# Moving the variance-product step of the PNA layer from GpSimd to the Vector engine, with a semaphore for the handover

A Trainium2 kernel in raw Bass, reviewed for correctness before it was run.

## The reference

~~~python
import numpy as np
import jax
import jax.numpy as jnp
def _softmax(x, axis=-1):
    return jax.nn.softmax(x, axis=axis)
def _gelu(x):
    return jax.nn.gelu(x, approximate=True)
def _silu(x):
    return jax.nn.silu(x)
def _sigmoid(x):
    return jax.nn.sigmoid(x)
def _layernorm(x, axis=-1, eps=1e-05):
    m = jnp.mean(x, axis=axis, keepdims=True)
    v = jnp.var(x, axis=axis, keepdims=True)
    return (x - m) / jnp.sqrt(v + eps)
def _scatter_add(tgt, idx, src, axis=0):
    return tgt.at[idx].add(src)
def _segment_sum(src, seg, n):
    return jax.ops.segment_sum(src, seg, n)
kernel_name = 'mk_adj_resnorm_d4_adj_r2_f97d93'
def setup_inputs(seed: int=0):
    np.random.seed(seed)
    _w = jnp.asarray
    def _rec_inputs():
        import jax
        import jax.numpy as jnp
        _gk = jax.random.key(seed)
        x = -0.003407 + 1.001 * jax.random.normal(jax.random.fold_in(_gk, 1), (64, 128, 64), jnp.float32)
        _a = jax.random.bernoulli(jax.random.fold_in(_gk, 2), 0.015625, (64, 128, 128))
        _a = jnp.logical_or(_a, jnp.swapaxes(_a, -1, -2))
        _a = jnp.logical_or(_a, jnp.eye(128, dtype=bool))
        _af = _a.astype(jnp.float32)
        adj = _af
        _nm = jnp.ones((64, 128), dtype=bool)
        nodemask = _nm
        return (x, adj, nodemask)
    x, adj, nodemask = _rec_inputs()
    def _L0_gnn_setup():
        import jax, jax.numpy as jnp
        import numpy as np
        B, N, DIN, DOUT = (8, 128, 64, 64)
        AVG_D_LOG = 4.86
        EPS = 1e-05
        NEG_BIG = 1000000000.0
        N_AGG, N_SCALE = (4, 3)
        def _pna_forward(x, adj, W_pre, b_pre, W_post, b_post):
            n = adj.shape[1]
            h_i = jnp.broadcast_to(x[:, :, None, :], (x.shape[0], n, n, x.shape[-1]))
            h_j = jnp.broadcast_to(x[:, None, :, :], (x.shape[0], n, n, x.shape[-1]))
            h_cat = jnp.concatenate([h_i, h_j], axis=-1)
            h_mod = jnp.einsum('bnme,ed->bnmd', h_cat, W_pre) + b_pre
            deg = adj.sum(-1)
            deg_safe = jnp.maximum(deg, 1.0)[..., None]
            mask = (adj > 0)[..., None]
            s1 = jnp.einsum('bnm,bnmd->bnd', adj, h_mod)
            mean = s1 / deg_safe
            s2 = jnp.einsum('bnm,bnmd->bnd', adj, h_mod * h_mod)
            var = jax.nn.relu(s2 / deg_safe - mean * mean)
            std = jnp.sqrt(var + EPS)
            mx = jnp.max(jnp.where(mask, h_mod, -NEG_BIG), axis=2)
            mn = jnp.min(jnp.where(mask, h_mod, NEG_BIG), axis=2)
            m = jnp.concatenate([mean, mx, mn, std], axis=-1)
            log_deg = jnp.log(deg + 1.0)[..., None]
            amp = m * (log_deg / AVG_D_LOG)
            att = m * (AVG_D_LOG / jnp.maximum(log_deg, EPS))
            m_all = jnp.concatenate([m, amp, att], axis=-1)
            m_cat = jnp.concatenate([x, m_all], axis=-1)
            return jnp.einsum('bne,ed->bnd', m_cat, W_post) + b_post
        key = jax.random.key(seed)
        k1, k2, k3, k4, k5, k6 = jax.random.split(key, 6)
        inp = jax.random.normal(k1, (B, N, DIN), dtype=jnp.float32)
        adj = jax.random.randint(k2, (B, N, N), 0, 2).astype(jnp.float32)
        W_pre = jax.random.normal(k3, (2 * DIN, DIN), dtype=jnp.float32) / np.sqrt(2 * DIN)
        b_pre = jnp.zeros((DIN,), dtype=jnp.float32)
        post_in = (N_AGG * N_SCALE + 1) * DIN
        W_post = jax.random.normal(k4, (post_in, DOUT), dtype=jnp.float32) / np.sqrt(post_in)
        b_post = jnp.zeros((DOUT,), dtype=jnp.float32)
        return {'input': inp, 'adj': adj, 'W_pre': W_pre, 'b_pre': b_pre, 'W_post': W_post, 'b_post': b_post}
    _L0_gnn_all = _L0_gnn_setup()
    _L0_gnn_in = {k: v for k, v in _L0_gnn_all.items() if k in ('W_pre', 'b_pre', 'W_post', 'b_post')}
    del _L0_gnn_all
    def _L1_gnn_setup():
        import jax, jax.numpy as jnp
        import numpy as np
        B, L, F = (8, 2048, 64)
        key = jax.random.key(seed)
        k1, k2, k3, k4 = jax.random.split(key, 4)
        text = jax.random.normal(k1, (B, L, F), dtype=jnp.float32)
        adj = jax.random.uniform(k2, (B, L, L), dtype=jnp.float32)
        weight = jax.random.normal(k3, (F, F), dtype=jnp.float32) * (1.0 / np.sqrt(F))
        bias = jax.random.normal(k4, (F,), dtype=jnp.float32) * 0.01
        return {'text': text, 'adj': adj, 'weight': weight, 'bias': bias}
    _L1_gnn_all = _L1_gnn_setup()
    _L1_gnn_in = {k: v for k, v in _L1_gnn_all.items() if k in ('weight', 'bias')}
    del _L1_gnn_all
    def _L2_gnn_setup():
        import jax, jax.numpy as jnp
        import numpy as np
        TAUS = [0.25, 0.5, 0.75]
        QWEIGHTS = [0.25, 0.5, 0.25]
        T_THRESH = 10
        K_DIL = 2
        EPS_GIN = 0.0
        def _dilate_adj(adj, mask):
            B, N, _ = adj.shape
            eye = jnp.eye(N, dtype=bool)
            adj_ = jnp.where(eye[None], 1.0, adj)
            nb = (adj_ > 0) & (~eye)[None]
            m = nb.sum(-1)
            rank = jnp.cumsum(nb, axis=-1) - 1
            skip = jnp.where(m > T_THRESH, (m + K_DIL - 1) // K_DIL, 1)
            do_dil = (skip > 1) & mask
            removed = nb & do_dil[..., None] & ((rank + 1) % skip[..., None] == 0)
            rem = removed | jnp.swapaxes(removed, 1, 2)
            return jnp.where(rem, 0.0, adj_)
        def _weighted_nanquantile_agg(x, valid):
            B, N, C = x.shape
            big = jnp.finfo(x.dtype).max / 4
            vals = jnp.where(valid[..., None], x[:, None, :, :], big)
            sv = jnp.sort(vals, axis=2)
            m = valid.sum(-1)
            mf = m.astype(x.dtype)
            def gather(idx):
                idxb = jnp.broadcast_to(idx[:, :, None, None], (B, N, 1, C))
                return jnp.take_along_axis(sv, idxb, axis=2)[:, :, 0, :]
            agg = jnp.zeros_like(x)
            for tau, wt in zip(TAUS, QWEIGHTS):
                pos = jnp.clip(tau * (mf - 1.0), 0.0)
                lo = jnp.floor(pos).astype(jnp.int32)
                hi = jnp.ceil(pos).astype(jnp.int32)
                frac = (pos - lo.astype(x.dtype))[..., None]
                q = gather(lo) * (1.0 - frac) + gather(hi) * frac
                agg = agg + wt * q
            return jnp.where((m > 0)[..., None], agg, 0.0)
        key = jax.random.key(seed)
        k0, k1, k2, k3 = jax.random.split(key, 4)
        B, N, C, H, CO = (4, 256, 64, 128, 64)
        x = jax.random.normal(k0, (B, N, C), dtype=jnp.float32)
        u = jax.random.uniform(k1, (B, N, N))
        a = (u < 0.03).astype(jnp.float32)
        adj = jnp.maximum(a, jnp.swapaxes(a, 1, 2))
        mask = jnp.broadcast_to(jnp.arange(N) < N - 32, (B, N))
        W1 = jax.random.normal(k2, (C, H), dtype=jnp.float32) * (1.0 / np.sqrt(C))
        b1 = jnp.zeros((H,), dtype=jnp.float32)
        W2 = jax.random.normal(k3, (H, CO), dtype=jnp.float32) * (1.0 / np.sqrt(H))
        b2 = jnp.zeros((CO,), dtype=jnp.float32)
        return {'x': x, 'adj': adj, 'mask': mask, 'W1': W1, 'b1': b1, 'W2': W2, 'b2': b2}
    _L2_gnn_all = _L2_gnn_setup()
    _L2_gnn_in = {k: v for k, v in _L2_gnn_all.items() if k in ('W1', 'b1', 'W2', 'b2')}
    del _L2_gnn_all
    def _L3_gnn_setup():
        import jax, jax.numpy as jnp
        import numpy as np
        key = jax.random.key(seed)
        k1, k2 = jax.random.split(key)
        B, N, D = (16, 1024, 64)
        nodes = jax.random.normal(k1, (B, N, D), dtype=jnp.float32)
        edges = jax.random.uniform(k2, (B, N, N), dtype=jnp.float32)
        return {'nodes': nodes, 'edges': edges}
    _L3_gnn_all = _L3_gnn_setup()
    _L3_gnn_in = {k: v for k, v in _L3_gnn_all.items() if k in ()}
    del _L3_gnn_all
    return {'x': x, 'adj': adj, 'nodemask': nodemask, 'L0_gnn_W_pre': _L0_gnn_in['W_pre'], 'L0_gnn_b_pre': _L0_gnn_in['b_pre'], 'L0_gnn_W_post': _L0_gnn_in['W_post'], 'L0_gnn_b_post': _L0_gnn_in['b_post'], 'L1_gnn_weight': _L1_gnn_in['weight'], 'L1_gnn_bias': _L1_gnn_in['bias'], 'L2_gnn_W1': _L2_gnn_in['W1'], 'L2_gnn_b1': _L2_gnn_in['b1'], 'L2_gnn_W2': _L2_gnn_in['W2'], 'L2_gnn_b2': _L2_gnn_in['b2']}
def reference(x, adj, nodemask, L0_gnn_W_pre, L0_gnn_b_pre, L0_gnn_W_post, L0_gnn_b_post, L1_gnn_weight, L1_gnn_bias, L2_gnn_W1, L2_gnn_b1, L2_gnn_W2, L2_gnn_b2):
    import jax
    import jax.numpy as jnp
    def _L0_gnn_ref(input, adj, W_pre, b_pre, W_post, b_post):
        import jax, jax.numpy as jnp
        import numpy as np
        B, N, DIN, DOUT = (8, 128, 64, 64)
        AVG_D_LOG = 4.86
        EPS = 1e-05
        NEG_BIG = 1000000000.0
        N_AGG, N_SCALE = (4, 3)
        def _pna_forward(x, adj, W_pre, b_pre, W_post, b_post):
            n = adj.shape[1]
            h_i = jnp.broadcast_to(x[:, :, None, :], (x.shape[0], n, n, x.shape[-1]))
            h_j = jnp.broadcast_to(x[:, None, :, :], (x.shape[0], n, n, x.shape[-1]))
            h_cat = jnp.concatenate([h_i, h_j], axis=-1)
            h_mod = jnp.einsum('bnme,ed->bnmd', h_cat, W_pre) + b_pre
            deg = adj.sum(-1)
            deg_safe = jnp.maximum(deg, 1.0)[..., None]
            mask = (adj > 0)[..., None]
            s1 = jnp.einsum('bnm,bnmd->bnd', adj, h_mod)
            mean = s1 / deg_safe
            s2 = jnp.einsum('bnm,bnmd->bnd', adj, h_mod * h_mod)
            var = jax.nn.relu(s2 / deg_safe - mean * mean)
            std = jnp.sqrt(var + EPS)
            mx = jnp.max(jnp.where(mask, h_mod, -NEG_BIG), axis=2)
            mn = jnp.min(jnp.where(mask, h_mod, NEG_BIG), axis=2)
            m = jnp.concatenate([mean, mx, mn, std], axis=-1)
            log_deg = jnp.log(deg + 1.0)[..., None]
            amp = m * (log_deg / AVG_D_LOG)
            att = m * (AVG_D_LOG / jnp.maximum(log_deg, EPS))
            m_all = jnp.concatenate([m, amp, att], axis=-1)
            m_cat = jnp.concatenate([x, m_all], axis=-1)
            return jnp.einsum('bne,ed->bnd', m_cat, W_post) + b_post
        return _pna_forward(input, adj, W_pre, b_pre, W_post, b_post)
    def _L1_gnn_ref(text, adj, weight, bias):
        import jax, jax.numpy as jnp
        import numpy as np
        B, L, F = (8, 2048, 64)
        hidden = jnp.einsum('blf,fo->blo', text, weight)
        out = jnp.einsum('bij,bjo->bio', adj, hidden)
        return out + bias
    def _L2_gnn_ref(x, adj, mask, W1, b1, W2, b2):
        import jax, jax.numpy as jnp
        import numpy as np
        TAUS = [0.25, 0.5, 0.75]
        QWEIGHTS = [0.25, 0.5, 0.25]
        T_THRESH = 10
        K_DIL = 2
        EPS_GIN = 0.0
        def _dilate_adj(adj, mask):
            B, N, _ = adj.shape
            eye = jnp.eye(N, dtype=bool)
            adj_ = jnp.where(eye[None], 1.0, adj)
            nb = (adj_ > 0) & (~eye)[None]
            m = nb.sum(-1)
            rank = jnp.cumsum(nb, axis=-1) - 1
            skip = jnp.where(m > T_THRESH, (m + K_DIL - 1) // K_DIL, 1)
            do_dil = (skip > 1) & mask
            removed = nb & do_dil[..., None] & ((rank + 1) % skip[..., None] == 0)
            rem = removed | jnp.swapaxes(removed, 1, 2)
            return jnp.where(rem, 0.0, adj_)
        def _weighted_nanquantile_agg(x, valid):
            B, N, C = x.shape
            big = jnp.finfo(x.dtype).max / 4
            vals = jnp.where(valid[..., None], x[:, None, :, :], big)
            sv = jnp.sort(vals, axis=2)
            m = valid.sum(-1)
            mf = m.astype(x.dtype)
            def gather(idx):
                idxb = jnp.broadcast_to(idx[:, :, None, None], (B, N, 1, C))
                return jnp.take_along_axis(sv, idxb, axis=2)[:, :, 0, :]
            agg = jnp.zeros_like(x)
            for tau, wt in zip(TAUS, QWEIGHTS):
                pos = jnp.clip(tau * (mf - 1.0), 0.0)
                lo = jnp.floor(pos).astype(jnp.int32)
                hi = jnp.ceil(pos).astype(jnp.int32)
                frac = (pos - lo.astype(x.dtype))[..., None]
                q = gather(lo) * (1.0 - frac) + gather(hi) * frac
                agg = agg + wt * q
            return jnp.where((m > 0)[..., None], agg, 0.0)
        dtp = x.dtype
        adj_d = _dilate_adj(adj, mask)
        agg = _weighted_nanquantile_agg(x, adj_d > 0)
        out = (1.0 + EPS_GIN) * x + agg
        h = jax.nn.relu(jnp.einsum('bnc,ch->bnh', out, W1) + b1)
        y = jnp.einsum('bnh,ho->bno', h, W2) + b2
        return y * mask[..., None].astype(dtp)
    def _L3_gnn_ref(nodes, edges):
        import jax, jax.numpy as jnp
        import numpy as np
        N = nodes.shape[1]
        A = edges + jnp.eye(N, dtype=edges.dtype)
        num = jnp.einsum('bij,bjd->bid', A, nodes)
        denom = jnp.sum(A, axis=2, keepdims=True)
        out = num / denom
        return jnp.where(jnp.isnan(out), jnp.zeros_like(out), out)
    x = _layernorm(x + _L0_gnn_ref(x, adj, L0_gnn_W_pre, L0_gnn_b_pre, L0_gnn_W_post, L0_gnn_b_post), axis=-1)
    x = _layernorm(x + _L1_gnn_ref(x, adj, L1_gnn_weight, L1_gnn_bias), axis=-1)
    x = _layernorm(x + _L2_gnn_ref(x, adj, nodemask, L2_gnn_W1, L2_gnn_b1, L2_gnn_W2, L2_gnn_b2), axis=-1)
    x = _layernorm(x + _L3_gnn_ref(x, adj), axis=-1)
    return x
_drawn_inputs = setup_inputs
def setup_inputs(seed=0):
    import zlib
    import numpy as np
    out = dict(_drawn_inputs(seed))
    spreads = {'L0_gnn_b_pre': (0.0, 0.1),
     'L0_gnn_b_post': (0.0, 0.1),
     'L2_gnn_b1': (0.0, 0.1),
     'L2_gnn_b2': (0.0, 0.1)}
    factors = {'L1_gnn_bias': 8.0}
    for name, (base, spread) in spreads.items():
        noise = np.random.default_rng([zlib.crc32(name.encode()), seed]).standard_normal(out[name].shape)
        drawn = base * np.exp(spread * noise) if base else spread * noise
        out[name] = jnp.asarray(drawn.astype(out[name].dtype))
    for name, factor in factors.items():
        out[name] = (out[name] * factor).astype(out[name].dtype)
    return out
~~~

## The kernel before

This version passed the check below.

Parts that the change does not touch are left out, as marked.

~~~python
from contextlib import ExitStack
import numpy as np
import concourse.bass as bass
from concourse import mybir
ALU = mybir.AluOpType
ACT = mybir.ActivationFunctionType
AX = mybir.AxisListType
F32 = mybir.dt.float32
BF16 = mybir.dt.bfloat16
I32 = mybir.dt.int32
U8 = mybir.dt.uint8
B, N, D, H = 64, 128, 64, 128
G = 8
NG = B // G
PAIRS = G // 2
C = G * D
LN_EPS = 1e-5
PNA_EPS = 1e-5
AVG_D_LOG = 4.86
DILATE_ABOVE = 10.0
TAUS = (0.25, 0.5, 0.75)
QUANTILE_WEIGHTS = (0.25, 0.5, 0.25)
NEG_BIG = 1.0e9
EMPTY = 2.0 ** 30
HUGE = 3.0e38
ROUND = 8388608.0
FLT_MAX = 3.4028234e38
MEMBER = 128.0
# ... lines 29 to 37 left out
RANKS = int(np.ceil(max(TAUS) * (K2 - 1))) + 1
INV, RATIO, AMP, ATT, RDEN, MASK, RDEN1 = range(7)
NF = 7
ROWW = 3 * NF + 1
KEEP = 3
ROWKEEP = 4
NETWORK = (
# ... lines 45 to 76 left out
    def __init__(self, n):
        self.n = n
        self.fast = n < NG
        self.g = n % NG
        self.blocks = range(1 if self.fast else 4)
    def dil(self, b=None):
        if self.fast:
            return self.n + 1
        return NG + 4 * (self.n - NG) + (3 if b is None else b) + 1
TENSOR_ORDER = """
    g0:3@-1 g0:4@-1 g0:5@-1 g0:6@-1 g0:7@-1 p2@-1 wr:0@-2 cr@-1 mt@-1 kc@0 yl:0@-1 kb@0 yl:1@-1 yr@0 wr:1@-2
    xt@0 b1@-1 wr:2@-2 b2@-1 wr:3@-2 ap@0 wr:4@-2 pre:0@0 wr:5@-2 qp@0 wr:6@-2 b3@-1 wr:7@-2 wr:8@-2 sm@0 ss@0
    g2:0@-1 c2@-2 g2:1@-1 c3@-2 g2:2@-1 p1@0 g2:3@-1 c6@-2 dt@0 va@0 g0:0@0 g0:1@0 g0:2@0"""
SCALAR_ORDER = """
    k2@-1 sd@-1 sg@-1 mts@-1 rank@0 n0q@-1 ysb@0 n0r@-1 b1e@-1 n1q@-1 xs@0 n1r@-1 adj@0 pre:0@0 xh@-1 qo@0 kn@0
    b3e@-1 e2:0@-1 c2e@-2 e2:1@-1 ac@0 n2q@-2 e2:2@-1 n2r@-2 k1@0 e2:3@-1 dtc@0 e0:0@0 e0:1@0 e0:2@0 n3q@-2
    pre:1@0 e0:3@0 e0:4@0 e0:5@0 n3r@-2 e0:6@0 e0:7@0 vt@0"""
VECTOR_ORDER = """
    kcn@0 so:38-43@-2 ys:0@-1 so:43-47@-2 zf:0@-1 so:47-58@-2 P@0 ys:1@-1 so:58-62@-2 zf:1@-1 so:62-65@-2 n0d@-1
    h2:0-1@-1 n0x@-1 so:65-68@-2 wg:0-1@-2 nb@0 wg:1-2@-2 h2:1-2@-1 wg:2-3@-2 z1@-1 h2:2-3@-1 pre:0@0 wg:3-4@-2
    n1d@-1 pre:1@0 wg:4-5@-2 n1x@-1 h2:3-4@-1 wg:5-6@-2 pre:2@0 wg:6-7@-2 h2:4-8@-1 wg:7-9@-2 h2:8-11@-1 ag@-2
    ng@0 rw@0 pre:3@0 em@0 mp@0 z2@-2 cm@1 n2d@-2 n2x@-2 me@0 dr@0 pre:4@0 h0:0-13@0 va2@0 so:0-10@-1 z3@-2
    so:10-15@-1 pre:5@0 so:15-20@-1 n3d@-2 so:20-33@-1 tr@0 n3x@-2 so:33-38@-1"""
GPSIMD_ORDER = """
    we@0 yy:0@0 yy:1@0 pre:1@1 pre:2@1 pb@1 sc@-2 pre:3@-1 p2p@0 p0@1 rp@1 sk@1 pre:0@2 ov@-2 se@1 xr@-1"""
SYNC_ORDER = """
    lr@-1 lc@-1 lx@-1"""
def adj_kernel(nc, x_nat, adj_rows, adj_cols, node_mask, wpack, wrows, out):
    with ExitStack() as ctx:
        def sb(name, shape, dt=F32):
            return ctx.enter_context(nc.sbuf_tensor(name, shape, dt))
        def sem(name):
            return ctx.enter_context(nc.semaphore(name))
        PG = [ctx.enter_context(nc.psum_tensor(f"ring{k}", [128, 512], F32)) for k in range(2)]
        PT = ctx.enter_context(nc.psum_tensor("relab", [128, 1024], F32))
        PQ = ctx.enter_context(nc.psum_tensor("pna", [128, 1024], F32))
        PZ = ctx.enter_context(nc.psum_tensor("rest", [128, 1024], F32))
        ident = sb("ident", [128, 128])
        identb = sb("identb", [128, 128], BF16)
        umx = sb("umx", [128, 130], BF16)
        full128 = sb("full128", [128, 128], BF16)
        onesb = sb("onesb", [128, 512], BF16)
        row0 = sb("row0", [128, 128], BF16)
        row0e = sb("row0e", [128, 128], BF16)
        nege = sb("nege", [128, D], BF16)
        tie = sb("tie", [128, 512], BF16)
# ... lines 123 to 165 left out
        R = sb("R", [128, G, N])
# ... lines 167 to 173 left out
        P = sb("P", [128, G, N])
# ... lines 175 to 202 left out
        QQ = sb("QQ", [128, G, 2, D])
# ... lines 204 to 230 left out
        gsum = room[:, C:2 * C].rearrange("p (g d) -> p g d", g=G)
        gtmp = room[:, 2 * C:4 * C].rearrange("p (k g d) -> p k g d", k=2, g=G)
        earlier = room[:, 4 * C:4 * C + N]
        post = room[:, 4 * C + N:4 * C + N + 3 * G].rearrange("p (k g) -> p k g", k=3)
        cntN = room[:, 4 * C + N + 3 * G:4 * C + N + 4 * G]
        vcol = room[:, 4 * C + N + 4 * G:4 * C + N + 5 * G]
        mxT = slot0[:, :, 0:N]
        spare = hot[:, :, :].rearrange("p g w -> p (g w)")
        below = spare[:, 0:C].rearrange("p (g d) -> p g d", g=G)
        pick = spare[:, C:C + N]
        w_in = sem("w_in")
        mask_in = sem("mask_in")
        bias_in = sem("bias_in")
        deg_in = [sem(f"deg_in{k}") for k in range(4)]
        made = sem("made")
        logs_in, logs, rows_in, rows_ok = (sem(n) for n in ("logs_in", "logs", "rows_in", "rows_ok"))
        wdve, vps, wok = sem("wdve"), sem("vps"), sem("wok")
        over_a, over_b, over_c = (sem(f"over_{k}") for k in "abc")
        r_in, c_in, xn_in, stored = sem("r_in"), sem("c_in"), sem("xn_in"), sem("stored")
        names = """cm kc_ps kcN gt kb_ps rank P Pb y_ps ysb nbY ap_ps adjP maskP sm_ps keyN dcol rowP skips
            p1_ps key1 selfT drop dt_ps dts va_ps validT p2_ps key2 cr_ps sgnT ovs
            xT_ps xTs qp_ps qh qs pS parts0p parts0 rp s_ps acs asq mean we vv std mT_ps mTs emp hot0 g0_ps slot0 mx
            yl_ps ys yy zf sq0 rd0 sd0 x1 ax_ps AxT z1_ps z1 sq1 rd1 sd1 x2 xT2_ps xT2 xh parts2
            hot2 g2_ps slot2 w_ps weighed o2T hT_ps hT y2_ps z2 sq2 rd2 sd2 x3 z3_ps xr z3 sq3 rd3 sd3 xo
            pick row_ps below below_ps gen_ps gmax gagg agT_ps cntN chain_dve chain_pool chain_act""".split()
        s = {n: sem(n) for n in names}
        def given(t, per=1, k=None):
            return t.n * per + (per if k is None else k)
        def before(eng, name, t, back=1, per=1, k=None):
            if t.fast and t.n >= back:
                eng.wait_ge(s[name], (t.n - back) * per + (per if k is None else k))
        def flat(ap):
            return ap.rearrange("p g d -> p (g d)")
        def bank(ps, k):
            return ps[:, k * 512:(k + 1) * 512]
        def parse(order):
            parsed = []
            for entry in order.split():
                name, lag = entry.split("@")
                name, _, which = name.partition(":")
                parsed.append((name, [int(k) for k in which.split("-") if k], int(lag)))
            return parsed
        def pipeline(order, part):
# ... lines 274 to 302 left out
        CHUNK = 16
# ... lines 304 to 306 left out
        FIRST, OTHERS = slice(0, CHUNK), slice(CHUNK, B)
# ... lines 308 to 323 left out
        def tensor_steps(pe):
# ... lines 325 to 327 left out
            def new(*a, **k):
                return mm(*a, start=True, stop=True, skip_group_check=True, **k)
            def cols(ps, g, n=N):
                return ps[:, g * n:(g + 1) * n]
            def kc(t):
                pe.wait_ge(s["cm"], given(t))
                before(pe, "sgnT", t)
                new(PT[:, 0:G], identb[:, :], tie8[:, :])
# ... lines 336 to 412 left out
            def xt(t):
# ... lines 414 to 416 left out
                for g in range(G):
                    a, c = g % 2, g // 2
                    last = new(PQ[64 * a:64 * a + 64, c * N:(c + 1) * N], xn[:, g, :], P[:, g, :])
                last.then_inc(s["xT_ps"], 1)
            def qp(t):
                pe.wait_ge(s["xTs"], given(t))
                pe.wait_ge(wok, 1)
                for h in range(2):
                    new(bank(PQ, h), rows3[:, :], biasb[:, 0, :])
                    for c in (2 * h, 2 * h + 1):
                        last = add(cols(PQ, c, 256), xT[:, c, :], bdqp)
                last.then_inc(s["qp_ps"], 1)
            def ss(t):
                pe.wait_ge(s["qs"], given(t))
                pe.wait_ge(s["pS"], given(t))
                for g in range(G):
                    last = new(cols(PQ, g), adjP[t.n % KEEP][:, g, :], QQ[:, g, :, :].rearrange("p k d -> p (k d)"))
                last.then_inc(s["s_ps"], 1)
            def mt(t):
                pe.wait_ge(s["acs"], given(t))
                pe.wait_ge(s["mean"], given(t))
                pe.wait_ge(s["std"], given(t))
                for g in range(G):
                    last = nc.tensor.transpose(cols(PQ, g), m4[:, g, :, :].rearrange("p k d -> p (k d)"), ident[:, :])
                last.then_inc(s["mT_ps"], 1)
            def g0(t, g):
                if g == 0:
                    pe.wait_ge(s["parts0"], given(t))
                    pe.wait_ge(s["emp"], given(t))
                    pe.wait_ge(wok, 2)
                for j, (lo, hi, slots_in) in enumerate(((0, SPLIT0, 4), (SPLIT0, W0, K0))):
# ... lines 448 to 450 left out
                    new(PG[which][:, 0:hi - lo], rowsel[:, g, :], emp[:, lo:hi])
                    pe.wait_ge(s["hot0"], given(t, K0, slots_in))
                    for part in range(3):
                        done = add(PG[which][:, 0:hi - lo], parts0[:, g, part, :, :].rearrange("p k d -> p (k d)"),
                                   hot[:, g, lo:hi])
                    done.then_inc(s["g0_ps"], 1)
            def yl(t, h):
                pe.wait_ge(s["mTs"], given(t))
                pe.wait_ge(s["mx"], given(t))
                if h:
                    pe.wait_ge(s["zf"], given(t, 2, h))
                for c in (2 * h, 2 * h + 1):
                    both = bank(PQ, c % 2).rearrange("p (a w) -> p a w", a=2)[:, :, 0:3 * D]
# ... lines 464 to 514 left out
            def c2(t):
                ahead = min(t.n + 1, NG - 1) if t.fast else t.n
                pe.wait_ge(s["xT2"], ahead + 1)
                pe.wait_ge(s["z1"], ahead + 1)
                pe.wait_ge(s["o2T"], given(t))
                for a in range(2):
# ... lines 521 to 579 left out
        def scalar_steps(act):
            A = nc.scalar.activation
# ... lines 582 to 590 left out
            def ysb(t):
                act.wait_ge(s["y_ps"], given(t))
                act.wait_ge(s["cm"], given(t))
                A(flat(Ysb[:, :, :]), PT[:, :], ACT.Copy).then_inc(s["ysb"], 1)
            def adj(t):
# ... lines 596 to 631 left out
            def xs(t):
                act.wait_ge(s["xT_ps"], given(t))
                before(act, "yl_ps", t, 1, 2)
                A(flat(xT[:, :, :]), PQ[:, 0:512], ACT.Copy).then_inc(s["xTs"], 1)
            def qo(t):
                both = PQ[:, :].rearrange("p (c k w) -> p c k w", c=PAIRS, k=2)
# ... lines 638 to 641 left out
                q, p = split(both[:, :, 0, :]), split(both[:, :, 1, :])
                act.wait_ge(s["qp_ps"], given(t))
                before(act, "yl_ps", t, 1, 2)
                before(act, "g0_ps", t, 1, 2 * G)
                before(act, "we", t)
                A(paired(QQ[:, :, 0, :]), q, ACT.Copy)
                A(paired(parts0[:, :, 0, 0, :]), q, ACT.Copy).then_inc(s["qh"], 1)
                A(paired(QQ[:, :, 1, :]), q, ACT.Square).then_inc(s["qs"], 1)
                A(paired(pS[:, :, :]), p, ACT.Copy).then_inc(s["pS"], 1)
            def ac(t):
                act.wait_ge(s["s_ps"], given(t))
                act.wait_ge(s["rowP"], given(t))
                act.wait_ge(s["parts0p"], given(t))
                for g in range(G):
                    last = A(QQ[:, g, :, :].rearrange("p k d -> p (k d)"), PQ[:, g * N:(g + 1) * N], ACT.Copy,
                             scale=rowP[t.n % ROWKEEP][:, g, INV:INV + 1])
                last.then_inc(s["acs"], 1)
                act.wait_ge(s["acs"], given(t))
                before(act, "rd1", t)
                A(sqF[:, :, :], QQ[:, :, 0, :], ACT.Square).then_inc(s["asq"], 1)
            def sd(t):
                act.wait_ge(s["vv"], given(t))
                before(act, "mT_ps", t)
                A(m4[:, :, 1, :], wv[:, :, :], ACT.Sqrt, bias=eps[:, 0:1]).then_inc(s["std"], 1)
            def mts(t):
                act.wait_ge(s["mT_ps"], given(t))
                act.wait_ge(s["we"], given(t))
                A(mT[:, :, :, :].rearrange("p g k d -> p (g k d)"), PQ[:, :], ACT.Copy).then_inc(s["mTs"], 1)
            def e0(t, g):
                if g == 0:
                    act.wait_ge(logs_in, 2)
                    before(act, "yl_ps", t, 1, 2)
                for j, (lo, hi) in enumerate(((0, SPLIT0), (SPLIT0, W0))):
                    act.wait_ge(s["g0_ps"], given(t, 2 * G, 2 * g + j + 1))
                    A(slot0[:, g, lo:hi], PG[ring["g0", t.n, 2 * g + j][0]][:, 0:hi - lo],
                      ACT.Copy).then_inc(s["slot0"], 1)
            def e2(t, c):
                if c == 0:
# ... lines 680 to 691 left out
            def n0q(t):
                act.wait_ge(s["vv"], given(t))
                square(t, sqF, zF, ("zf", given(t, 2)), "sq0")
            def n0r(t):
# ... lines 696 to 729 left out
        def scalar_fast(act):
            part = scalar_steps(act)
            def logarithm(graphs, number):
                act.wait_ge(logs_in, number)
                nc.scalar.activation(rtmp[:, 1, graphs], rtmp[:, 0, graphs], ACT.Ln).then_inc(logs, 1)
            def pre(t, k):
                if t.n == 0:
                    logarithm((FIRST, OTHERS)[k], k + 1)
            act.wait_ge(made, 3)
            pipeline(SCALAR_ORDER, dict(part, pre=pre))
        def gpsimd_steps(pool):
            V = nc.gpsimd
# ... lines 742 to 811 left out
            def factor(t, which):
                return rowP[t.n % ROWKEEP][:, :, which:which + 1].broadcast_to([128, G, D])
            def pb(t):
                pool.wait_ge(s["P"], given(t))
                before(pool, "va_ps", t)
                V.tensor_copy(flat(Pb[:, :, :]), flat(P[:, :, :])).then_inc(s["Pb"], 1)
            def se(t):
                pool.wait_ge(s["p1_ps"], given(t))
                V.affine_select(out=selfT[:, :, :], in_=maskP[:, :, :], compare_op=ALU.not_equal, fill=1.0, base=0,
                                pattern=[[0, G], [-1, N]], channel_multiplier=1).then_inc(s["selfT"], 1)
            def sk(t, b=0):
                pool.wait_ge(s["dcol"], t.dil(b))
                if t.dil(b) > 1:
                    pool.wait_ge(s["drop"], t.dil(b) - 1)
                m, on = dcol[:, 0, :], dcol[:, 1, :]
                own(V.tensor_scalar(skp[:, 0, :], m, 0.5, 0.25, ALU.mult, ALU.add))
                own(V.tensor_scalar(skp[:, 1, :], skp[:, 0, :], ROUND, None, ALU.add))
                V.tensor_scalar(skp[:, 2, :], m, DILATE_ABOVE, None, ALU.is_gt)
                own(V.tensor_scalar(skp[:, 0, :], skp[:, 1, :], -ROUND, None, ALU.add))
                own(V.tensor_tensor(skp[:, 2, :], skp[:, 2, :], on, ALU.mult))
                own(V.tensor_tensor(skp[:, 3, :], skp[:, 0, :], skp[:, 2, :], ALU.mult))
                own(V.tensor_tensor(skp[:, 4, :], skp[:, 3, :], skp[:, 2, :], ALU.add))
                own(V.tensor_scalar(skp[:, 4, :], skp[:, 4, :], -1.0, None, ALU.add))
                V.tensor_tensor(skp[:, 5, :], skp[:, 4, :], skp[:, 3, :], ALU.add).then_inc(s["skips"], 1)
            def p0(t):
                pool.wait_ge(s["qh"], given(t))
                before(pool, "g0_ps", t, 1, 2 * G)
                parts(QQ[:, :, 0, :], lambda k: parts0[:, :, k, 0, :])
                pool.sem_inc(s["parts0p"], 1)
            def rpd(t):
                pool.wait_ge(s["pS"], given(t))
                pool.wait_ge(s["rowP"], given(t))
                before(pool, "mean", t)
                ins = V.tensor_tensor(rp[:, :, :], pS[:, :, :], factor(t, RATIO), ALU.mult)
                ins.then_inc(s["rp"], 1)
                pool.wait_ge(s["rp"], given(t))
                own(V.tensor_tensor(pS[:, :, :], pS[:, :, :], rp[:, :, :], ALU.subtract))
            def we(t):
                pool.wait_ge(s["mean"], given(t))
                before(pool, "std", t)
                own(V.tensor_tensor(wv[:, :, :], m4[:, :, 0, :], QQ[:, :, 0, :], ALU.add))
                own(V.tensor_tensor(wv[:, :, :], wv[:, :, :], pS[:, :, :], ALU.mult))
                V.tensor_tensor(wv[:, :, :], wv[:, :, :], QQ[:, :, 1, :], ALU.add).then_inc(s["we"], 1)
            def yy_(t, h):
                pool.wait_ge(s["ys"], given(t, 2, h + 1))
                if t.n or h:
                    pool.wait_ge(s["zf"], given(t, 2, h))
                V.tensor_tensor(yy[:, :, :], ys[:, :, 0, :], ys[:, :, 1, :], ALU.add).then_inc(s["yy"], 1)
            def p2p(t):
                pool.wait_ge(s["xh"], given(t))
                before(pool, "g2_ps", t, 1, 2 * PAIRS)
                parts(x2[t.n % 2][:, :, :], lambda k: parts2[:, :, k, :])
                pool.sem_inc(s["parts2"], 1)
            def ov(t):
                pool.wait_ge(s["sgnT"], given(t))
                if t.n:
                    pool.wait_ge(s["ovs"], t.n)
                V.tensor_tensor(flat(ovs[:, :, :]), flat(ovs[:, :, :]), flat(sgnT[t.n % KEEP][:, :, :]),
                                ALU.add).then_inc(s["ovs"], 1)
            def xr_(t):
                pool.wait_ge(s["x3"], given(t))
                before(pool, "z3", t)
                V.tensor_tensor(xr[:, :, :], x3[:, :, :], factor(t, RDEN1), ALU.mult).then_inc(s["xr"], 1)
            def sc(t):
                pool.wait_ge(s["xo"], given(t))
                pool.wait_ge(s["rowP"], given(t))
                for g in range(G):
                    nc.gpsimd.indirect_dma_start(
                        out=out, out_offset=bass.IndirectOffsetOnAxis(ap=idx[t.n % ROWKEEP][:, g:g + 1], axis=0),
                        in_=xo[:, g, :], in_offset=None).then_inc(stored, 16)
            once = (constants, lambda: split_rows(FIRST, 1), tables, lambda: split_rows(OTHERS, 2))
            def pre(t, k):
                if t.n == 0:
                    once[k]()
            return dict(pre=pre, pb=pb, se=se, sk=sk, p0=p0, rp=rpd,
                        we=we, yy=yy_, p2p=p2p, ov=ov, xr=xr_, sc=sc)
        def gpsimd_fast(pool):
            part = gpsimd_steps(pool)
            pipeline(GPSIMD_ORDER, part)
        def vector_steps(dve):
            V = nc.vector
            count = [0]
            marks = {}
            def mark(what, ins):
                count[0] += 1
                ins.then_inc(s["chain_dve"], 1)
                marks[what] = count[0]
            def need(what):
                if what in marks:
                    dve.wait_ge(s["chain_dve"], marks[what])
            def own(ins):
                mark("own", ins)
                need("own")
            def per_row(ap, n=D):
                return ap.unsqueeze(2).broadcast_to([128, ap.shape[1], n])
            def factor(t, which, n=G):
                return rowP[t.n % ROWKEEP][:, :, which:which + 1].broadcast_to([128, n, D])
# ... lines 909 to 933 left out
            def weigh_in():
# ... lines 935 to 940 left out
                own(V.tensor_scalar(rawmean[:, :], rawmean[:, :], 1.0 / D, None, ALU.mult))
                V.tensor_tensor(raw[:, :, :], raw[:, :, :], per_row(rawmean[:, :]), ALU.subtract).then_inc(wdve, 1)
                dve.wait_ge(wdve, 1)
                V.tensor_copy(bdw[0:64, 0, :], raw[0:64, 1, :])
# ... lines 945 to 1037 left out
            def cm_(t):
                dve.wait_ge(c_in, 16 * given(t))
                before(dve, "kb_ps", t)
                V.tensor_scalar(flat(Cm[:, :, :]), flat(Cc[:, :, :]), 0.0, None, ALU.is_gt).then_inc(s["cm"], 1)
            def kcn(t):
                dve.wait_ge(s["kc_ps"], given(t))
                before(dve, "rank", t)
# ... lines 1045 to 1050 left out
            def P_(t):
# ... lines 1052 to 1056 left out
                V.tensor_tensor(P[:, :, :], place[:, :].unsqueeze(1).broadcast_to([128, G, N]),
                                per_row(ssum[:, :], N), ALU.is_equal).then_inc(s["P"], 1)
            def nb(t, b=0):
                dve.wait_ge(s["ysb"], given(t))
                if t.dil(b) > 1:
                    dve.wait_ge(s["sm_ps"], t.dil(b) - 1)
                at = slice(32 * b, 32 * b + 32)
                V.scalar_tensor_tensor(out=nbY[:, :, :], in0=P[:, :, at], scalar=HUGE, in1=Ysb[:, :, at],
                                       op0=ALU.mult, op1=ALU.is_lt).then_inc(s["nbY"], 1)
            def mp(t):
                dve.wait_ge(s["adjP"], given(t))
                before(dve, "va_ps", t)
                V.tensor_scalar(flat(maskP[:, :, :]), flat(adjP[t.n % KEEP][:, :, :]), 0.0, None,
                                ALU.is_gt).then_inc(s["maskP"], 1)
            def rw(t):
                dve.wait_ge(s["sm_ps"], t.dil(0))
                before(dve, "xr", t, ROWKEEP)
# ... lines 1074 to 1079 left out
                V.tensor_tensor(idx[t.n % ROWKEEP][:, :], all_[:, :, ROWW - 1], base[:, t.g * G:(t.g + 1) * G],
                                ALU.add).then_inc(s["rowP"], 1)
            def dr(t, b=0):
                dve.wait_ge(s["keyN"], t.dil(b))
                dve.wait_ge(s["skips"], t.dil(b))
# ... lines 1085 to 1093 left out
                last.then_inc(s["drop"], 1)
            def em(t):
                dve.wait_ge(s["rowP"], given(t))
                before(dve, "g0_ps", t, 1, 2 * G)
                V.tensor_scalar(emp[:, :], pcol[:, :], nkS[:, t.g:t.g + 1], -EMPTY, ALU.is_gt,
                                ALU.mult).then_inc(s["emp"], 1)
            def h0(t, lo, hi):
                dve.wait_ge(s["key1"], given(t))
                before(dve, "g2_ps", t, 1, 2 * PAIRS)
                for k in range(lo, hi):
                    V.tensor_scalar(hot[:, :, OFF0[k]:OFF0[k] + CAP0[k]], key1[:, :, 0:CAP0[k]], k + 1.0, None,
                                    ALU.is_equal).then_inc(s["hot0"], 1)
            def h2(t, lo, hi):
                dve.wait_ge(s["key2"], given(t))
                dve.wait_ge(s["g0_ps"], given(t, 2 * G))
                for k in range(lo, hi):
                    V.tensor_scalar(hot[:, :, OFF2[k]:OFF2[k] + CAP2[k]], key2[t.n % 2][:, :, 0:CAP2[k]], k + 1.0, None,
                                    ALU.is_equal).then_inc(s["hot2"], 1)
            def ng(t):
                dve.wait_ge(s["qh"], given(t))
                dve.wait_ge(s["parts0p"], given(t))
                V.tensor_scalar(parts0[:, :, :, 1, :].rearrange("p g k d -> p (g k) d"),
                                parts0[:, :, :, 0, :].rearrange("p g k d -> p (g k) d"), -1.0, None,
                                ALU.mult).then_inc(s["parts0"], 1)
            def me(t):
                dve.wait_ge(s["acs"], given(t))
                dve.wait_ge(s["rp"], given(t))
                before(dve, "mT_ps", t)
                V.tensor_tensor(m4[:, :, 0, :], rp[:, :, :], QQ[:, :, 0, :], ALU.add).then_inc(s["mean"], 1)
            def va2(t):
                dve.wait_ge(s["we"], given(t))
                dve.wait_ge(s["asq"], given(t))
                own(V.tensor_tensor(wv[:, :, :], wv[:, :, :], sqF[:, :, :], ALU.max))
                V.tensor_tensor(wv[:, :, :], wv[:, :, :], sqF[:, :, :], ALU.subtract).then_inc(s["vv"], 1)
            def tr(t):
                dve.wait_ge(s["slot0"], given(t, 2 * G))
                def at(k, n, c=None):
                    return slot0[:, :, OFF0[k]:OFF0[k] + (c or n)]
                def fold(dst, src):
                    return V.tensor_tensor(dst, dst, src, ALU.max)
                mark("narrow", fold(slot0[:, :, OFF0[8]:OFF0[10]], slot0[:, :, OFF0[10]:OFF0[12]]))
                mark("wide", fold(slot0[:, :, 0:256], slot0[:, :, 256:512]))
                need("narrow")
                mark("narrow", fold(at(8, 16), at(9, 16)))
                need("wide")
                mark("wide", V.scalar_tensor_tensor(out=mxT, in0=at(0, 128), scalar=-NEG_BIG, in1=at(1, 128),
                                                    op0=ALU.max, op1=ALU.max))
                for a, b in ((8, 12), (7, 8), (6, 7), (5, 6), (4, 5)):
                    need("narrow")
                    mark("narrow", fold(at(a, CAP0[b]), at(b, CAP0[b])))
                need("narrow")
                fold(at(0, 96), at(4, 96)).then_inc(s["mx"], 1)
            def y4():
                return PQ[:, :].rearrange("p (g w) -> p g w", g=4)
            def ys_(t, h):
                dve.wait_ge(s["yl_ps"], given(t, 2, h + 1))
                if t.n or h:
                    dve.wait_ge(s["yy"], given(t, 2, h))
                V.tensor_tensor(ys[:, :, :, :], y4()[:, :, D:3 * D].rearrange("p g (f d) -> p g f d", f=2),
                                rowP[t.n % ROWKEEP][:, 4 * h:4 * h + 4, AMP:ATT + 1].unsqueeze(3).broadcast_to(
                                    [128, 4, 2, D]), ALU.mult).then_inc(s["ys"], 1)
            def zf_(t, h):
                dve.wait_ge(s["yy"], given(t, 2, h + 1))
                if h == 0:
                    before(dve, "x2", t)
                V.tensor_tensor(zF[:, 4 * h:4 * h + 4, :], y4()[:, :, 0:D], yy[:, :, :],
                                ALU.add).then_inc(s["zf"], 1)
            def summed(t, st, sq, squared, signal):
                dve.wait_ge(s[squared], given(t))
                V.tensor_reduce(st[:, 0, :], sq[:, :, :], AX.X, ALU.add).then_inc(s[signal], 1)
            def norm(t, dst, z, st, rooted, signal):
                dve.wait_ge(s[rooted], given(t))
                own(V.reciprocal(st[:, 2, :], st[:, 1, :]))
                V.tensor_tensor(dst, z[:, :, :], per_row(st[:, 2, :]), ALU.mult).then_inc(s[signal], 1)
            def n0d(t):
                summed(t, stF, sqF, "sq0", "rd0")
            def n0x(t):
                before(dve, "ax_ps", t)
                norm(t, x1[:, :, :], zF, stF, "sd0", "x1")
            def z1_(t):
                dve.wait_ge(s["z1_ps"], given(t))
                dve.wait_ge(s["x1"], given(t))
                V.tensor_tensor(flat(zF[:, :, :]), PZ[:, 512:1024], flat(x1[:, :, :]), ALU.add).then_inc(s["z1"], 1)
            def n1d(t):
                summed(t, stF, sqF, "sq1", "rd1")
            def n1x(t):
                norm(t, x2[t.n % 2][:, :, :], zF, stF, "sd1", "x2")
            def wire(w, side, c):
                if side:
                    return swap[:, :, OFF2[w] - 128:OFF2[w] - 128 + c]
                return slot2[:, :, OFF2[w]:OFF2[w] + c]
            def so(t, lo, hi):
                for k in range(lo, min(hi, len(steps))):
                    layer, is_min, a, sa, b, sb_ = steps[k]
# ... lines 1188 to 1218 left out
            def z2_(t):
# ... lines 1220 to 1222 left out
                own(V.tensor_tensor(zB[:, :, :], PZ[:, 0:512].rearrange("p (g d) -> p g d", g=G), factor(t, MASK),
                                    ALU.mult))
                V.tensor_tensor(zB[:, :, :], zB[:, :, :], x2[t.n % 2][:, :, :], ALU.add).then_inc(s["z2"], 1)
            def n2d(t):
                summed(t, stB, sqB, "sq2", "rd2")
            def n2x(t):
                before(dve, "z3_ps", t)
                before(dve, "xr", t)
                norm(t, x3[:, :, :], zB, stB, "sd2", "x3")
            def z3_(t):
                dve.wait_ge(s["z3_ps"], given(t))
                own(V.tensor_tensor(zB[:, :, :], PZ[:, 512:1024].rearrange("p (g d) -> p g d", g=G), factor(t, RDEN),
                                    ALU.mult))
                dve.wait_ge(s["xr"], given(t))
                V.tensor_tensor(zB[:, :, :], zB[:, :, :], xr[:, :, :], ALU.add).then_inc(s["z3"], 1)
            def n3d(t):
                summed(t, stB, sqB, "sq3", "rd3")
# ... lines 1240 to 1248 left out
            def flip_fills():
                own(V.tensor_scalar(row0e[:, :], row0e[:, :], -1.0, None, ALU.mult))
                own(V.tensor_scalar(nege[:, :], nege[:, :], -1.0, None, ALU.mult))
            def general0(t):
                dve.wait_ge(s["key1"], given(t))
                own(V.memset(mxT, -NEG_BIG))
# ... lines 1255 to 1307 left out
                                PT[:, 0:512].rearrange("p (c n) -> p c n", c=PAIRS), ALU.add).then_inc(s["o2T"], 1)
            def check_counts():
                own(V.tensor_reduce(excess[0:KR0, 2:3], nkS[:, :], AX.X, ALU.max))
                own(V.tensor_tensor(excess[0:KR0, 0:1], excess[0:KR0, 2:3], cap0[:, :], ALU.is_gt))
                dve.wait_ge(s["ovs"], NG)
                dve.wait_ge(s["xo"], NG)
                tmp = zB[0:32, :, :].rearrange("p g d -> p (g d)").rearrange("p (c n) -> p c n", c=PAIRS)
                beyond = zF[0:32, 0:2, :].rearrange("p g d -> p (g d)")
                own(V.tensor_scalar(tmp, ovs[:, :, :], 0.5 - NG, None, ALU.is_gt))
                own(V.tensor_scalar(beyond, place[0:32, :], cap2[:, 0:1], None, ALU.is_ge))
                own(V.tensor_tensor(tmp, tmp, beyond.unsqueeze(1).broadcast_to([32, PAIRS, N]), ALU.mult))
                own(V.tensor_reduce(excess[0:32, 1:2], tmp.rearrange("p c n -> p (c n)"), AX.X, ALU.max))
                V.tensor_tensor(excess[:, 3:4], excess[:, 0:1], excess[:, 1:2], ALU.max).then_inc(over_a, 1)
                dve.wait_ge(over_b, 1)
                own(V.tensor_reduce(over[0:1, :], PZ[0:1, 0:128], AX.X, ALU.max))
                V.tensor_copy(overi[0:1, :], over[0:1, :]).then_inc(over_c, 1)
            once = (prepare, weigh_in, tables, rank_weights, lambda: degrees(OTHERS), lambda: factors(OTHERS, 2))
            def pre(t, k):
                if t.n == 0:
                    once[k]()
            return dict(pre=pre, flip_fills=flip_fills, cm=cm_, kcn=kcn, P=P_, nb=nb, mp=mp, rw=rw, dr=dr, em=em, h0=h0, h2=h2,
                        ng=ng, me=me, va2=va2, tr=tr, ys=ys_, zf=zf_, n0d=n0d, n0x=n0x, z1=z1_, n1d=n1d, n1x=n1x, so=so,
                        wg=wg, ag=ag, z2=z2_, n2d=n2d, n2x=n2x, z3=z3_, n3d=n3d, n3x=n3x, general0=general0,
                        general2=general2, check_counts=check_counts)
        def vector_fast(dve):
            part = vector_steps(dve)
            pipeline(VECTOR_ORDER, part)
            part["check_counts"]()
        with nc.Block() as block:
            block.sync(sync_fast)
            block.tensor(tensor_fast)
            block.scalar(scalar_fast)
            block.gpsimd(gpsimd_fast)
            block.vector(vector_fast)
        GENERAL = {
            "tensor": """kc kb yr ap sm:0 p1 dt:0 sm:1 dt:1 sm:2 dt:2 sm:3 dt:3 va p2 cr xt qp ss mt general0 yl:0 yl:1
                b1 b2 b3 general2 c2 c3 c6""",
            "scalar": """rank ysb adj kn:0 k1 dtc:0 kn:1 dtc:1 kn:2 dtc:2 kn:3 dtc:3 vt k2 sg xs qo ac sd mts n0q n0r
                b1e n1q n1r b3e xh c2e n2q n2r n3q n3r""",
            "gpsimd": "pb sk:0 se sk:1 sk:2 sk:3 p0 rp we yy:0 yy:1 p2p xr sc",
            "vector": """cm kcn P nb:0 mp rw dr:0 nb:1 dr:1 nb:2 dr:2 nb:3 dr:3 ng me va2 general0 ys:0 zf:0 ys:1 zf:1
                n0d n0x z1 n1d n1x general2 z2 n2d n2x z3 n3d n3x""",
        }
        def general(part, order, t):
            for step in order.split():
                name, _, which = step.partition(":")
                part[name](t, *([int(which)] if which else []))
        any_over = nc.values_load(overi[0:1, 0:1], min_val=0, max_val=1)
        with nc.If(any_over > 0):
            for n in range(NG, 2 * NG):
                t = Turn(n)
                with nc.Block() as block:
                    @block.sync
                    def _(sp):
                        part = sync_steps(sp)
                        for name in ("lc", "lr", "lx"):
                            part[name](t)
                        sp.wait_ge(stored, 16 * G * (n + 1))
                    @block.tensor
                    def _(pe):
                        general(tensor_steps(pe), GENERAL["tensor"], t)
                    @block.scalar
# ... lines 1370 to 1382 left out
def kernel(**inputs):
# ... lines 1384 to 1414 left out
    for name, v in laid.items():
        v = np.ascontiguousarray(v)
        arrays[f"{name}_dram"] = v
        args.append(nc.dram_tensor(f"{name}_dram", v.shape, mybir.dt.from_np(v.dtype), kind="ExternalInput").ap())
    args.append(nc.dram_tensor("out_dram", (B * N, D), F32, kind="ExternalOutput").ap())
# ... lines 1420 to 1423 left out
~~~

## The change

The step `we`, which forms (mean + adjacency mean of q) times the residual of p plus the second moment, leaves the GpSimd queue and joins the Vector queue directly after `me`, which produces its first input. GpSimd still computes `rp` and subtracts it from `pS`. It now announces the subtraction on a new semaphore `ps`, which the Vector step waits on before it multiplies. This removes the Vector to GpSimd to Vector round trip before `va2` and frees GpSimd time for its other steps.

~~~diff
--- before.py
+++ after.py
@@ -94,12 +94,12 @@
 VECTOR_ORDER = """
     kcn@0 so:38-43@-2 ys:0@-1 so:43-47@-2 zf:0@-1 so:47-58@-2 P@0 ys:1@-1 so:58-62@-2 zf:1@-1 so:62-65@-2 n0d@-1
     h2:0-1@-1 n0x@-1 so:65-68@-2 wg:0-1@-2 nb@0 wg:1-2@-2 h2:1-2@-1 wg:2-3@-2 z1@-1 h2:2-3@-1 pre:0@0 wg:3-4@-2
     n1d@-1 pre:1@0 wg:4-5@-2 n1x@-1 h2:3-4@-1 wg:5-6@-2 pre:2@0 wg:6-7@-2 h2:4-8@-1 wg:7-9@-2 h2:8-11@-1 ag@-2
-    ng@0 rw@0 pre:3@0 em@0 mp@0 z2@-2 cm@1 n2d@-2 n2x@-2 me@0 dr@0 pre:4@0 h0:0-13@0 va2@0 so:0-10@-1 z3@-2
+    ng@0 rw@0 pre:3@0 em@0 mp@0 z2@-2 cm@1 n2d@-2 n2x@-2 me@0 we@0 dr@0 pre:4@0 h0:0-13@0 va2@0 so:0-10@-1 z3@-2
     so:10-15@-1 pre:5@0 so:15-20@-1 n3d@-2 so:20-33@-1 tr@0 n3x@-2 so:33-38@-1"""
 GPSIMD_ORDER = """
-    we@0 yy:0@0 yy:1@0 pre:1@1 pre:2@1 pb@1 sc@-2 pre:3@-1 p2p@0 p0@1 rp@1 sk@1 pre:0@2 ov@-2 se@1 xr@-1"""
+    yy:0@0 yy:1@0 pre:1@1 pre:2@1 pb@1 sc@-2 pre:3@-1 p2p@0 p0@1 rp@1 sk@1 pre:0@2 ov@-2 se@1 xr@-1"""
 SYNC_ORDER = """
     lr@-1 lc@-1 lx@-1"""
 def adj_kernel(nc, x_nat, adj_rows, adj_cols, node_mask, wpack, wrows, out):
     with ExitStack() as ctx:
@@ -248,9 +248,9 @@
         over_a, over_b, over_c = (sem(f"over_{k}") for k in "abc")
         r_in, c_in, xn_in, stored = sem("r_in"), sem("c_in"), sem("xn_in"), sem("stored")
         names = """cm kc_ps kcN gt kb_ps rank P Pb y_ps ysb nbY ap_ps adjP maskP sm_ps keyN dcol rowP skips
             p1_ps key1 selfT drop dt_ps dts va_ps validT p2_ps key2 cr_ps sgnT ovs
-            xT_ps xTs qp_ps qh qs pS parts0p parts0 rp s_ps acs asq mean we vv std mT_ps mTs emp hot0 g0_ps slot0 mx
+            xT_ps xTs qp_ps qh qs pS parts0p parts0 rp ps s_ps acs asq mean we vv std mT_ps mTs emp hot0 g0_ps slot0 mx
             yl_ps ys yy zf sq0 rd0 sd0 x1 ax_ps AxT z1_ps z1 sq1 rd1 sd1 x2 xT2_ps xT2 xh parts2
             hot2 g2_ps slot2 w_ps weighed o2T hT_ps hT y2_ps z2 sq2 rd2 sd2 x3 z3_ps xr z3 sq3 rd3 sd3 xo
             pick row_ps below below_ps gen_ps gmax gagg agT_ps cntN chain_dve chain_pool chain_act""".split()
         s = {n: sem(n) for n in names}
@@ -844,15 +844,9 @@
                 before(pool, "mean", t)
                 ins = V.tensor_tensor(rp[:, :, :], pS[:, :, :], factor(t, RATIO), ALU.mult)
                 ins.then_inc(s["rp"], 1)
                 pool.wait_ge(s["rp"], given(t))
-                own(V.tensor_tensor(pS[:, :, :], pS[:, :, :], rp[:, :, :], ALU.subtract))
-            def we(t):
-                pool.wait_ge(s["mean"], given(t))
-                before(pool, "std", t)
-                own(V.tensor_tensor(wv[:, :, :], m4[:, :, 0, :], QQ[:, :, 0, :], ALU.add))
-                own(V.tensor_tensor(wv[:, :, :], wv[:, :, :], pS[:, :, :], ALU.mult))
-                V.tensor_tensor(wv[:, :, :], wv[:, :, :], QQ[:, :, 1, :], ALU.add).then_inc(s["we"], 1)
+                V.tensor_tensor(pS[:, :, :], pS[:, :, :], rp[:, :, :], ALU.subtract).then_inc(s["ps"], 1)
             def yy_(t, h):
                 pool.wait_ge(s["ys"], given(t, 2, h + 1))
                 if t.n or h:
                     pool.wait_ge(s["zf"], given(t, 2, h))
@@ -883,9 +877,9 @@
             def pre(t, k):
                 if t.n == 0:
                     once[k]()
             return dict(pre=pre, pb=pb, se=se, sk=sk, p0=p0, rp=rpd,
-                        we=we, yy=yy_, p2p=p2p, ov=ov, xr=xr_, sc=sc)
+                        yy=yy_, p2p=p2p, ov=ov, xr=xr_, sc=sc)
         def gpsimd_fast(pool):
             part = gpsimd_steps(pool)
             pipeline(GPSIMD_ORDER, part)
         def vector_steps(dve):
@@ -1119,8 +1113,16 @@
                 dve.wait_ge(s["acs"], given(t))
                 dve.wait_ge(s["rp"], given(t))
                 before(dve, "mT_ps", t)
                 V.tensor_tensor(m4[:, :, 0, :], rp[:, :, :], QQ[:, :, 0, :], ALU.add).then_inc(s["mean"], 1)
+            def we(t):
+                dve.wait_ge(s["mean"], given(t))
+                dve.wait_ge(s["rp"], given(t))
+                before(dve, "std", t)
+                own(V.tensor_tensor(wv[:, :, :], m4[:, :, 0, :], QQ[:, :, 0, :], ALU.add))
+                dve.wait_ge(s["ps"], given(t))
+                own(V.tensor_tensor(wv[:, :, :], wv[:, :, :], pS[:, :, :], ALU.mult))
+                V.tensor_tensor(wv[:, :, :], wv[:, :, :], QQ[:, :, 1, :], ALU.add).then_inc(s["we"], 1)
             def va2(t):
                 dve.wait_ge(s["we"], given(t))
                 dve.wait_ge(s["asq"], given(t))
                 own(V.tensor_tensor(wv[:, :, :], wv[:, :, :], sqF[:, :, :], ALU.max))
@@ -1325,9 +1327,9 @@
             def pre(t, k):
                 if t.n == 0:
                     once[k]()
             return dict(pre=pre, flip_fills=flip_fills, cm=cm_, kcn=kcn, P=P_, nb=nb, mp=mp, rw=rw, dr=dr, em=em, h0=h0, h2=h2,
-                        ng=ng, me=me, va2=va2, tr=tr, ys=ys_, zf=zf_, n0d=n0d, n0x=n0x, z1=z1_, n1d=n1d, n1x=n1x, so=so,
+                        ng=ng, me=me, we=we, va2=va2, tr=tr, ys=ys_, zf=zf_, n0d=n0d, n0x=n0x, z1=z1_, n1d=n1d, n1x=n1x, so=so,
                         wg=wg, ag=ag, z2=z2_, n2d=n2d, n2x=n2x, z3=z3_, n3d=n3d, n3x=n3x, general0=general0,
                         general2=general2, check_counts=check_counts)
         def vector_fast(dve):
             part = vector_steps(dve)
@@ -1343,10 +1345,10 @@
             "tensor": """kc kb yr ap sm:0 p1 dt:0 sm:1 dt:1 sm:2 dt:2 sm:3 dt:3 va p2 cr xt qp ss mt general0 yl:0 yl:1
                 b1 b2 b3 general2 c2 c3 c6""",
             "scalar": """rank ysb adj kn:0 k1 dtc:0 kn:1 dtc:1 kn:2 dtc:2 kn:3 dtc:3 vt k2 sg xs qo ac sd mts n0q n0r
                 b1e n1q n1r b3e xh c2e n2q n2r n3q n3r""",
-            "gpsimd": "pb sk:0 se sk:1 sk:2 sk:3 p0 rp we yy:0 yy:1 p2p xr sc",
-            "vector": """cm kcn P nb:0 mp rw dr:0 nb:1 dr:1 nb:2 dr:2 nb:3 dr:3 ng me va2 general0 ys:0 zf:0 ys:1 zf:1
+            "gpsimd": "pb sk:0 se sk:1 sk:2 sk:3 p0 rp yy:0 yy:1 p2p xr sc",
+            "vector": """cm kcn P nb:0 mp rw dr:0 nb:1 dr:1 nb:2 dr:2 nb:3 dr:3 ng me we va2 general0 ys:0 zf:0 ys:1 zf:1
                 n0d n0x z1 n1d n1x general2 z2 n2d n2x z3 n3d n3x""",
         }
         def general(part, order, t):
             for step in order.split():
~~~

## The check

The check is the build for the chip, then a run in the instruction-level simulator with its race detector on. The run must end, and the outputs must be finite and agree with the reference within bounds. The ways it can end:

A. it passes
B. a data race: two accesses to the same memory (SBUF, PSUM or DRAM) that nothing orders, a PSUM bank conflict among them
C. a semaphore race: a wait that different increments can meet, or an increment or clear that is not ordered with a wait and can change what the wait sees
D. deadlock or hang: instructions wait on each other for ever, whether the build finds the cycle, the simulator stops, or the run times out
E. NaN or inf turns up in an output or on the way
F. wrong values: finite, but they differ from the reference by more than the check allows
G. a read of memory that was never written or still holds another tile's data, or an access out of bounds
H. the build refuses the kernel: no space, an operand or instruction that the hardware rules do not allow, or a check of the builder such as low-precision accumulation
I. the chip stops the program with an error

## The review, before the run

**`pS`, the riskiest buffer.** Scalar `qo` writes it, GpSimd `rpd` subtracts in place, and Vector `we` reads it.
- Read after write: the subtraction carries `.then_inc(s["ps"], 1)`, and `we` has `dve.wait_ge(s["ps"], given(t))` before the multiply. There is one increment per turn and the wait is for t+1, so counts match in the fast loop and in the general turns 8 to 15.
- Write after read: `qo(t)` has `before(act, "we", t)`. `we(t-1)` increments only after its multiply, which itself waited on `ps(t-1)`.

**`rp`, with the pool's `own` dropped.** GpSimd no longer waits for its own subtraction, so `rpd(t)` could overwrite `rp` under the read of turn t-1. The wait on `pS(t)` closes this through the chain `ps(t-1)`, `we(t-1)`, `qo(t)`, `pS(t)`. The Vector reader `me(t-1)` is covered by `before(pool, "mean", t)`.

**`wv`.** `we` and `va2` are now on one engine, with `sd` reading on Scalar.
- `before(dve, "std", t)` orders the first write after `sd(t-1)`. That also puts it after the unawaited last write of `va2(t-1)`, because `sd` waited on `vv`.
- The in-place chain uses `own` twice, and `va2` still waits on `we`. The Trainium skill's Vector engine page says program order does not protect a same-engine read after write. Here every such step has a semaphore.

**`m4` and `QQ`.** `we` waits on `mean(t)`, and `me` had waited on `acs(t)`. `QQ` is rewritten by `qo(t+1)`, behind `we(t)`. `mts` also still waits on `we(t)`, which matters if `mT` shares that storage.

**Ordering lost by accident deserves the least trust.** The old `we(t)` signal came from the start of pool iteration t, so it also published the tail of iteration t-1: `sk(t)`, `ov(t-3)`, `se(t)`, `xr(t-2)`. The new `ps(t)` sits at `rp@1`, ahead of all four.
- `sk(t)` reads `dcol`. `dr(t)` waits on `skips`, and `nb(t+1)` follows it on Vector and feeds the `sm` and `kn` of the next turn.
- `ov(t-3)` reads the `sgnT` slot that `sg(t)` rewrites. `se(t)` follows `ov(t-3)` in the pool queue. Its `selfT(t)` should feed `va(t)` and then `vt(t)`, which precedes `sg(t)` on Scalar. The bodies of `va`, `vt` and `sg` are not shown, so this is inferred.
- `se(t)` reads `maskP`, which `mp` protects with `before(dve, "va_ps", t)`.
- `xr(t-2)` is awaited by name in `z3_`, `n2x` and `rw`.
- `pb(t)` and `p2p(t-1)` precede `rp(t)` in pool order, and `me(t)` waits on `rp(t)`. `P` and `x2` keep their ordering.

In the other direction, the pool no longer waits on `mean(t)` and `std(t-1)`. Its next step `yy(t, 0)` waits on `ys(t)`, which follows `yl_ps(t)`, `mTs(t)` and `std(t)`. That is stronger.

**Deadlock.**
- `me(t)` already needed `rp(t)`, and `ps(t)` is the next pool instruction with no outside wait.
- `std(t-1)` is already implied when Vector reaches `we(t)`, because `ys:0@-1` earlier in that iteration needed `yl_ps(t-1)`.
- At t=0 `before` waits on nothing.
- The general lists put `we` between `me` and `va2`, with the pool's `rp` before its `yy`.

**Semaphores.** `ps` and `we` each have a single incrementing engine and a monotone count. The listed semaphores come to about 132 of the 256 on the core, of which some are reserved, and `ps` is a key distinct from `pS`.

**Build and numerics.** The operands are the same [128, 8, 64] views, all SBUF and all starting at partition 0, so no quadrant rule applies. The arithmetic order is unchanged. All names come from the enclosing scope, `we` is in the Vector dictionary, and no pool order names it any more. No lag extreme changes, so the pipeline range is unaffected.

Chances: A 92%, B 4%, C 1%, D 1%, E 0.5%, F 0.5%, G 0.5%, H 0.5%, I 0%.

Forecast: A

## The result

The version passed the check. It also gave the right result on a Trainium2 chip.

## Which parts matter

Each of these was run through the same check:

- the change without its part at lines 848 to 854 (from `own(V.tensor_tensor(pS[:, :, :], pS[:, :, :], rp[:, :, :], ALU.subtrac`) of the kernel before: deadlocked ("DeadlockException: Deadlock detected! / simulate(): machine quiescent with 13 timeline(s) still parked — deadlock: /   core 0 I-218: parked on DeviceAcquire { device: Engine { engine: PE, component: WAIT_STAGE }, role: OTHER, parts: DeviceParts { mask: 65535, mode: 0 } }")

## Why

**The handover of `pS` from GpSimd to Vector.** In code order, GpSimd's `rpd` writes `rp`, waits on it, and subtracts in place. It now ends with `V.tensor_tensor(pS[:, :, :], pS[:, :, :], rp[:, :, :], ALU.subtract).then_inc(s["ps"], 1)`. Vector's `we` comes after `me`. It adds into `wv`, then executes `dve.wait_ge(s["ps"], given(t))`, then multiplies by `pS`. Each turn gives one increment, and `given(t)` is t+1, so the wait for turn t is met by exactly the increments of turns 0 to t.

The run with a part left out confirms that this increment is essential. With lines 848 to 854 kept as before, the subtraction ends in `own(...)`, and the old `we` body stays defined on GpSimd but is no longer listed or called. Nothing then increments `ps`. Vector's first `we` waits for 1 and never gets it. Behind it in the Vector queue stand `dr`, `h0` and `va2`. `va2` signals `vv`, Scalar's `sd` waits on `vv`, and the Tensor step `mt` waits on `std`. The message shows 13 timelines parked and names one on PE. Which PE step I-218 is, and what the other twelve wait for, is not printed.

The opposite slip would keep the increment and drop the wait. Vector's multiply would then be unordered with GpSimd's subtraction, because of the two signals of `rpd` `me` waits only on `rp`, which is signalled before the subtraction starts (not run).

**Reuse of `pS` and `QQ`.** Scalar's `qo` rewrites both behind `before(act, "we", t)`. The signal `we` now comes from Vector's last operation, after the multiply has read `pS` and while completing the read of `QQ[:, :, 1, :]`. That multiply had waited on `ps`, so the signal also implies that GpSimd finished subtracting. Signalling `we` after the first add instead would leave the wait in `va2` short of the last add, and the next `qo` would depend for this order on its other waits, such as the one on `yl_ps`, which follows `mTs`, `std` and `vv` (not run).

**Reuse of `rp`.** GpSimd lost the `own` after its subtraction. The next `rpd` is still held: it waits on `pS(t)`, which follows `we(t-1)`, which follows `ps(t-1)`. The other reader, `me`, is covered by `before(pool, "mean", t)`.

**The `wv` chain.** Two `own(...)` waits separate the three operations of `we`, and `va2` waits on `we`. Across turns, `before(dve, "std", t)` puts the first write after Scalar's `sd(t-1)` has read `wv`. Since `sd` waits on `vv`, the last write of `va2(t-1)` is covered too.

**Order that the old `we` carried by accident.** GpSimd used to wait on `mean` and `std` at the head of its iteration, and its signal published the tail of the previous one. `xr` is awaited by name in `z3_`, and `mp` guards `maskP` with `before(dve, "va_ps", t)`. The full version passed with the race detector on.

**What is not settled.** The chain protecting `sgnT` runs through steps that are not printed. The wait on `rp` inside `we` looks redundant, since `me` waited on it just before (not run). No evidence shows whether the branch under `nc.If(any_over > 0)` executed. A passing build does show that its step lists resolve, since `part[name]` is looked up while tracing.

## On a chip

The result states that this version also gave the right values on a Trainium2 chip, so functional agreement there is shown for that run. Whether the move saves time is open, since no timing is shown. The skill's GPSIMD page says consecutive Pool instructions are no barrier between the cores, and warns of a read of partitions that a different core wrote; `rpd` works elementwise on the same partitions, so that warning does not by itself decide whether the removed `own` matters. That the cross-engine chain replaces it rests on the code.

## The review in hindsight

The review was right, and the deciding step was the treatment of `pS`: it matched the one increment per turn against `dve.wait_ge(s["ps"], given(t))` and then followed `before(act, "we", t)` to the next write. The run with the GpSimd part left out shows that the first half of that check carries real weight.

It also asked what the old `we` signal had ordered by its place in the GpSimd queue, and marked as inferred the `sgnT` chain that the printed code cannot close.

One small gap is real. It counted `ps` for the general turns 8 to 15, but did not say that `before` does nothing there, because it tests `t.fast`. Reuse of buffers across those turns therefore rests on other order, presumably the block boundaries, which the review never named.

## What to carry to other kernels

When a step moves to another engine, what it reads from a producer left on the old engine needs a signal that the new reader waits on, or a draining all-engine barrier between the two; a self-wait such as `own` does not make the new reader wait. Here, leaving the increment out while keeping the wait deadlocked the run. Also list what the step's old signal and its place in the old queue had ordered, for both the reuse of its inputs and its neighbours, and find a named wait for each.
